# A change to a kernel

A Trainium2 kernel in Tile for eight cores. Each change is traced through the code before it is run; then its result is given, and at the end why.

## The inputs

From the reference program:

~~~python
kernel_name = 'mk_macaron_d2_jaxref_r8_9ea596'
~~~

The reference program's inputs, by name, type and shape, before any split over the cores:

~~~text
L0_attn_x: bfloat16 [32, 256, 128]
L0_attn_w_qkv: bfloat16 [384, 128]
L0_attn_w_proj: bfloat16 [128, 128]
L0_attn_b_proj: bfloat16 [128]
L0_ffn_W_r: bfloat16 [128, 128]
L0_ffn_W_k: bfloat16 [128, 128]
L0_ffn_W_v: bfloat16 [128, 128]
L0_ffn_mu_r: bfloat16 [128]
L0_ffn_mu_k: bfloat16 [128]
L1_attn_W_qkv: bfloat16 [128, 3072]
L1_attn_b_qkv: bfloat16 [3072]
L1_attn_W_out: bfloat16 [1024, 128]
L1_attn_b_out: bfloat16 [128]
L1_ffn_weight: bfloat16 [128, 128]
L1_ffn_alpha: bfloat16 [1]
L1_ffn_bias: bfloat16 [128]
~~~

## The kernel

This version passes the check below. Lines that stand in the diff are not repeated here, as marked.

~~~python
# ... lines 1 to 5 stand in the diff
F32 = mybir.dt.float32
BF16 = mybir.dt.bfloat16
ALU = mybir.AluOpType
ACT = mybir.ActivationFunctionType
AX = mybir.AxisListType
NB = 4
EPS = 1e-5
def input_shard_spec():
    return {"L0_attn_x": (("core_a", "core_b", "hbm"), None, None)}
def _consts():
    ident = np.eye(128, dtype=np.float32)
    pos = np.zeros((256, 64), np.float64)
    div = np.exp(np.arange(0, 64, 2) * -(np.log(10000.0) / 64))
    p = np.arange(256)[:, None]
    pos[:, 0::2] = np.sin(p * div)
    pos[:, 1::2] = np.cos(p * div)
    perm = np.concatenate([np.arange(0, 256, 2), np.arange(1, 256, 2)])
    posT = pos[perm].T.astype(np.float32)
    posT = np.concatenate([posT, posT], 0)
    return ident, posT
def kernel(tc, ins, outs):
    nc = tc.nc
    x_in = ins["L0_attn_x"]
    out = outs[0]
# ... lines 30 to 290 stand in the diff
                            nc.tensor.matmul(sps[a][:, kc, :], lhsT=kT[a * 64:(a + 1) * 64, c, kc * 128:(kc + 1) * 128],
                                             rhs=qT[a * 64:(a + 1) * 64, c, :], start=True, stop=True)
                    for a in range(2):
# ... lines 294 to 310 stand in the diff
                for c in range(8):
                    nc.tensor.transpose(ot_ps[:, c, :], on[:, t, c * 128:(c + 1) * 128], ident[:])
                ot = wk.tile([128, 8, 128], BF16, name="ot", tag="ot", bufs=2)
# ... lines 314 to 332 stand in the diff
~~~

## The check

Each version is built for the chip and then run in the instruction-level simulator with its race detector on. The run must end, and the outputs must be finite and agree with the reference within bounds. A version can fail by a data race, a semaphore race, a deadlock, NaN or inf, wrong values, a read of memory that it has not written, or a refusal by the build. The simulator fills memory that was never written with NaN and refuses most reads of bytes that still belong to an earlier tile. Tile gives a tile its slot at its first write; tiles of one tag take their slots in the order in which the code first writes them, while other ready work may be reordered; a deadlock over slots is found when the kernel is built.

## Change 1, to the kernel above

~~~diff
--- before.py
+++ after.py
@@ -1,5 +1,6 @@
 import numpy as np
 import ml_dtypes
+from contextlib import ExitStack
 import concourse.bass as bass
 import concourse.tile as tile
 from concourse import mybir
@@ -30,261 +31,297 @@
     ident_np, pos_np = _consts()
     ident_d = nc.inline_tensor(ident_np.astype(ml_dtypes.bfloat16), name="c_ident")
     pos_d = nc.inline_tensor(pos_np, name="c_pos")
-    from contextlib import ExitStack
     with ExitStack() as es:
         cst = es.enter_context(tc.sbuf_pool(name="cst", bufs=1))
-        wk = es.enter_context(tc.sbuf_pool(name="wk", bufs=2))
-        sm = es.enter_context(tc.sbuf_pool(name="sm", bufs=6))
-        pp = es.enter_context(tc.sbuf_pool(name="pp", bufs=8))
+        wk = es.enter_context(tc.sbuf_pool(name="wk", bufs=4))
+        sm = es.enter_context(tc.sbuf_pool(name="sm", bufs=8))
+        pp = es.enter_context(tc.sbuf_pool(name="pp", bufs=10))
         ps = es.enter_context(tc.psum_pool(name="ps", bufs=6))
         pso = es.enter_context(tc.psum_pool(name="pso", bufs=1))
         def pst(shape, dt=F32):
             return ps.tile(shape, dt, tag="g", name="g")
-        x = [cst.tile([128, 2, 128], F32, name=f"x{b}") for b in range(NB)]
-        xin = [cst.tile([128, 2, 128], BF16, name=f"xin{b}") for b in range(NB)]
-        ident = cst.tile([128, 128], BF16, name="ident")
-        nc.sync.dma_start(out=xin[0][:], in_=x_in[0].rearrange("(p t) c -> p t c", t=2))
+        def ct(shape, dt, name):
+            return cst.tile(shape, dt, name=name)
+        x = [ct([128, 2, 128], F32, f"x{b}") for b in range(NB)]
+        xin = [ct([128, 2, 128], BF16, f"xin{b}") for b in range(NB)]
+        ident = ct([128, 128], BF16, "ident")
+        mhalf = ct([128, 2], F32, "mhalf")
+        nc.gpsimd.memset(mhalf[:], -0.5)
+        def load_x(eng, b):
+            eng.dma_start(out=xin[b][:], in_=x_in[b].rearrange("(p t) c -> p t c", t=2))
+        def load(eng, shape, name, src, dt=BF16):
+            t = ct(shape, dt, name)
+            eng.dma_start(out=t[:], in_=src)
+            return t
+        load_x(nc.sync, 0)
         nc.scalar.dma_start(out=ident[:], in_=ident_d[:, :])
-        wr_n = cst.tile([128, 128], BF16, name="wr_n")
-        wk_n = cst.tile([128, 128], BF16, name="wk_n")
-        wv_n = cst.tile([128, 128], BF16, name="wv_n")
-        nc.scalar.dma_start(out=wr_n[:], in_=ins["L0_ffn_W_r"][:, :])
-        nc.sync.dma_start(out=wk_n[:], in_=ins["L0_ffn_W_k"][:, :])
-        mu = cst.tile([128, 2], BF16, name="mu")
+        wk_n = load(nc.sync, [128, 128], "wk_n", ins["L0_ffn_W_k"][:, :])
+        wr_n = load(nc.scalar, [128, 128], "wr_n", ins["L0_ffn_W_r"][:, :])
+        mu = ct([128, 2], BF16, "mu")
+        nc.gpsimd.dma_start(out=mu[:, 1:2], in_=ins["L0_ffn_mu_k"][:].rearrange("(c o) -> c o", o=1))
         nc.gpsimd.dma_start(out=mu[:, 0:1], in_=ins["L0_ffn_mu_r"][:].rearrange("(c o) -> c o", o=1))
-        nc.gpsimd.dma_start(out=mu[:, 1:2], in_=ins["L0_ffn_mu_k"][:].rearrange("(c o) -> c o", o=1))
-        nc.sync.dma_start(out=wv_n[:], in_=ins["L0_ffn_W_v"][:, :])
-        nc.sync.dma_start(out=xin[1][:], in_=x_in[1].rearrange("(p t) c -> p t c", t=2))
-        wqkv0 = cst.tile([128, 3, 128], BF16, name="wqkv0")
-        nc.scalar.dma_start(out=wqkv0[:], in_=ins["L0_attn_w_qkv"][:, :].rearrange("(g h) c -> h g c", g=3))
-        wp_n = cst.tile([128, 128], BF16, name="wp_n")
-        nc.scalar.dma_start(out=wp_n[:], in_=ins["L0_attn_w_proj"][:, :])
-        nc.sync.dma_start(out=xin[2][:], in_=x_in[2].rearrange("(p t) c -> p t c", t=2))
-        nc.sync.dma_start(out=xin[3][:], in_=x_in[3].rearrange("(p t) c -> p t c", t=2))
-        bp_bc = cst.tile([128, 128], BF16, name="bp_bc")
-        nc.gpsimd.dma_start(out=bp_bc[:], in_=ins["L0_attn_b_proj"][:].partition_broadcast(128))
-        tw_n = cst.tile([128, 128], BF16, name="tw_n")
-        nc.sync.dma_start(out=tw_n[:], in_=ins["L1_ffn_weight"][:, :])
-        al_bc = cst.tile([128, 1], BF16, name="al_bc")
-        nc.gpsimd.dma_start(out=al_bc[:], in_=ins["L1_ffn_alpha"][:].partition_broadcast(128))
-        fb_bc = cst.tile([128, 128], BF16, name="fb_bc")
-        nc.gpsimd.dma_start(out=fb_bc[:], in_=ins["L1_ffn_bias"][:].partition_broadcast(128))
-        w1 = cst.tile([128, 3072], BF16, name="w1")
-        nc.sync.dma_start(out=w1[:], in_=ins["L1_attn_W_qkv"][:, :])
-        bq_n = cst.tile([24, 128], BF16, name="bq_n")
-        nc.sync.dma_start(out=bq_n[:], in_=ins["L1_attn_b_qkv"][:].rearrange("(a p) -> a p", p=128))
-        wo = cst.tile([128, 8, 128], BF16, name="wo")
-        nc.sync.dma_start(out=wo[:], in_=ins["L1_attn_W_out"][:, :].rearrange("(a p) e -> p a e", p=128))
-        bo_bc = cst.tile([128, 128], BF16, name="bo_bc")
-        nc.gpsimd.dma_start(out=bo_bc[:], in_=ins["L1_attn_b_out"][:].partition_broadcast(128))
-        posT = cst.tile([128, 256], F32, name="posT")
-        nc.sync.dma_start(out=posT[:], in_=pos_d[:, :])
-        mhalf = cst.tile([128, 2], F32, name="mhalf")
-        nc.gpsimd.memset(mhalf[:], -0.5)
-        ones_f = cst.tile([128, 128], F32, name="ones_f")
-        nc.gpsimd.memset(ones_f[:], 1.0)
-        vt = [cst.tile([128, 2, 16, 65], BF16, name=f"vt{b}") for b in range(NB)]
-        for b in range(NB):
-            nc.gpsimd.memset(vt[b][:, :, :, 64:65], 1.0)
-        xtz = [cst.tile([128, 2, 130], BF16, name=f"xtz{b}") for b in range(NB)]
+        load_x(nc.sync, 1)
+        wv_n = load(nc.scalar, [128, 128], "wv_n", ins["L0_ffn_W_v"][:, :])
+        load_x(nc.sync, 2)
+        load_x(nc.sync, 3)
+        wqkv0 = load(nc.sync, [128, 3, 128], "wqkv0", ins["L0_attn_w_qkv"][:, :].rearrange("(g h) c -> h g c", g=3))
+        wp_n = load(nc.sync, [128, 128], "wp_n", ins["L0_attn_w_proj"][:, :])
+        bp_bc = load(nc.sync, [128, 128], "bp_bc", ins["L0_attn_b_proj"][:].partition_broadcast(128))
+        tw_n = load(nc.sync, [128, 128], "tw_n", ins["L1_ffn_weight"][:, :])
+        al_bc = load(nc.sync, [128, 1], "al_bc", ins["L1_ffn_alpha"][:].partition_broadcast(128))
+        fb_bc = load(nc.sync, [128, 128], "fb_bc", ins["L1_ffn_bias"][:].partition_broadcast(128))
+        bq_n = load(nc.sync, [24, 128], "bq_n", ins["L1_attn_b_qkv"][:].rearrange("(a p) -> a p", p=128))
+        w1 = load(nc.sync, [128, 3072], "w1", ins["L1_attn_W_qkv"][:, :])
+        posT = load(nc.sync, [128, 256], "posT", pos_d[:, :], F32)
+        wo = load(nc.sync, [128, 8, 128], "wo", ins["L1_attn_W_out"][:, :].rearrange("(a p) e -> p a e", p=128))
+        bo_bc = load(nc.sync, [128, 128], "bo_bc", ins["L1_attn_b_out"][:].partition_broadcast(128))
+        vt = [ct([128, 2, 16, 65], BF16, f"vt{b}") for b in range(NB)]
+        xtz = [ct([128, 2, 130], BF16, f"xtz{b}") for b in range(NB)]
         for b in range(NB):
             nc.gpsimd.memset(xtz[b][:, 1, 0:2], 0.0)
-        omu = cst.tile([128, 4], F32, name="omu")
-        nc.vector.tensor_copy(out=omu[:, 0:2], in_=mu[:])
-        nc.vector.tensor_scalar(out=omu[:, 2:4], in0=mu[:], scalar1=-1.0, scalar2=1.0, op0=ALU.mult, op1=ALU.add)
+        mine = ct([128, NB, 256], BF16, "mine")
+        every = ct([128, 8, NB, 256], BF16, "every")
+        rall = ct([128, NB, 4, 2, 4], F32, "rall")
+        W = {}
         def transposed(src_ap):
             t = pst([128, 128], BF16)
             nc.tensor.transpose(t[:], src_ap, ident[:])
             return t
-        wT = {}
-        for nm, src, j in (("r", wr_n, 0), ("k", wk_n, 1)):
-            t = transposed(src[:])
-            a = cst.tile([128, 128], BF16, name=f"w{nm}a")
-            p = cst.tile([128, 128], BF16, name=f"w{nm}p")
-            nc.vector.tensor_scalar(out=a[:], in0=t[:], scalar1=omu[:, j:j + 1], scalar2=None, op0=ALU.mult)
-            nc.vector.tensor_scalar(out=p[:], in0=t[:], scalar1=omu[:, 2 + j:3 + j], scalar2=None, op0=ALU.mult)
-            wT[nm] = (a, p)
-        t = transposed(wv_n[:])
-        wvT = cst.tile([128, 128], BF16, name="wvT")
-        nc.vector.tensor_scalar(out=wvT[:], in0=t[:], scalar1=0.25, scalar2=None, op0=ALU.mult)
-        t = pst([128, 128])
-        nc.tensor.matmul(t[:], lhsT=wqkv0[:, 0, :], rhs=wqkv0[:, 1, :], start=True, stop=True)
-        Am = cst.tile([128, 128], BF16, name="Am")
-        nc.vector.tensor_scalar(out=Am[:], in0=t[:], scalar1=float(1.0 / np.sqrt(np.float32(8))), scalar2=None, op0=ALU.mult)
-        t = transposed(wqkv0[:, 2, :])
-        wv0T = cst.tile([128, 128], BF16, name="wv0T")
-        nc.vector.tensor_copy(out=wv0T[:], in_=t[:])
-        t = pst([128, 128], BF16)
-        wp_perm = cst.tile([128, 2, 64], BF16, name="wp_perm")
-        nc.gpsimd.tensor_copy(out=wp_perm[:], in_=wp_n[:].rearrange("e (i t) -> e t i", t=2))
-        nc.tensor.transpose(t[:], wp_perm.rearrange("e t i -> e (t i)"), ident[:])
-        wpT = cst.tile([128, 128], BF16, name="wpT")
-        nc.vector.tensor_copy(out=wpT[:], in_=t[:])
-        asum = cst.tile([128, 1], F32, name="asum")
-        nc.vector.tensor_reduce(out=asum[:], in_=tw_n[:], axis=AX.X, op=ALU.add, apply_absolute_value=True)
-        t = pst([128, 1])
-        nc.tensor.matmul(t[:], lhsT=ones_f[:], rhs=asum[:], start=True, stop=True)
-        dl = cst.tile([128, 2], F32, name="dl")
-        nc.vector.tensor_scalar(out=dl[:, 0:1], in0=t[:], scalar1=1.0 / 16384.0, scalar2=0.7, op0=ALU.mult, op1=ALU.mult)
-        nc.vector.tensor_scalar(out=dl[:, 1:2], in0=dl[:, 0:1], scalar1=-1.0, scalar2=None, op0=ALU.mult)
-        tneg = cst.tile([128, 128], BF16, name="tneg")
-        tter = cst.tile([128, 128], BF16, name="tter")
-        nc.vector.tensor_scalar(out=tneg[:], in0=tw_n[:], scalar1=dl[:, 1:2], scalar2=None, op0=ALU.is_lt)
-        nc.vector.scalar_tensor_tensor(out=tter[:], in0=tw_n[:], scalar=dl[:, 0:1], in1=tneg[:], op0=ALU.is_gt, op1=ALU.subtract)
-        t = transposed(tter[:])
-        alf = cst.tile([128, 1], F32, name="alf")
-        nc.vector.tensor_scalar(out=alf[:], in0=al_bc[:], scalar1=0.5, scalar2=None, op0=ALU.mult)
-        weT = cst.tile([128, 128], BF16, name="weT")
-        nc.vector.tensor_scalar(out=weT[:], in0=t[:], scalar1=alf[:], scalar2=None, op0=ALU.mult)
-        fbh = cst.tile([128, 128], F32, name="fbh")
-        nc.gpsimd.tensor_scalar(out=fbh[:], in0=fb_bc[:], scalar1=0.5, scalar2=None, op0=ALU.mult)
-        t = pst([128, 24], BF16)
-        nc.tensor.transpose(t[:], bq_n[:], ident[0:24, 0:24])
-        bqT = cst.tile([128, 24], F32, name="bqT")
-        nc.vector.tensor_copy(out=bqT[:], in_=t[:])
-        posb = cst.tile([128, 8, 256], F32, name="posb")
-        for c in range(8):
-            nc.gpsimd.tensor_scalar(out=posb[:, c, :], in0=posT[:], scalar1=bqT[:, 8 + c:9 + c], scalar2=None, op0=ALU.add)
-        bvb = cst.tile([128, 8, 128], BF16, name="bvb")
-        nc.gpsimd.tensor_copy(out=bvb[:], in_=bqT[:, 16:24].unsqueeze(2).to_broadcast([128, 8, 128]))
-        t = pst([128, 128])
-        for c in range(8):
-            nc.tensor.matmul(t[:], lhsT=bvb[:, c, :], rhs=wo[:, c, :], start=(c == 0), stop=(c == 7))
-        cvec = cst.tile([128, 128], F32, name="cvec")
-        nc.vector.tensor_tensor(out=cvec[:], in0=t[:], in1=bo_bc[:], op=ALU.add)
-        def bc2(ap):
-            return ap.unsqueeze(1).to_broadcast([128, 2, 128])
-        def ln(xb, tag, dest=None):
+        def setup_ffn0():
+            omu = ct([128, 4], F32, "omu")
+            nc.vector.tensor_copy(out=omu[:, 0:2], in_=mu[:])
+            nc.vector.tensor_scalar(out=omu[:, 2:4], in0=mu[:], scalar1=-1.0, scalar2=1.0, op0=ALU.mult, op1=ALU.add)
+            for nm, src, j in (("k", wk_n, 1), ("r", wr_n, 0)):
+                t = transposed(src[:])
+                a, p = ct([128, 128], BF16, f"w{nm}a"), ct([128, 128], BF16, f"w{nm}p")
+                nc.vector.tensor_scalar(out=a[:], in0=t[:], scalar1=omu[:, j:j + 1], scalar2=None, op0=ALU.mult)
+                nc.vector.tensor_scalar(out=p[:], in0=t[:], scalar1=omu[:, 2 + j:3 + j], scalar2=None, op0=ALU.mult)
+                W[nm] = (a, p)
+            t = transposed(wv_n[:])
+            wvT = ct([128, 128], BF16, "wvT")
+            nc.vector.tensor_scalar(out=wvT[:], in0=t[:], scalar1=0.25, scalar2=None, op0=ALU.mult)
+            W["v"] = wvT
+        def setup_rest():
+            t = pst([128, 128])
+            nc.tensor.matmul(t[:], lhsT=wqkv0[:, 0, :], rhs=wqkv0[:, 1, :], start=True, stop=True)
+            Am = ct([128, 128], BF16, "Am")
+            nc.vector.tensor_scalar(out=Am[:], in0=t[:], scalar1=float(1.0 / np.sqrt(np.float32(8))), scalar2=None, op0=ALU.mult)
+            t = transposed(wqkv0[:, 2, :])
+            wv0T = ct([128, 128], BF16, "wv0T")
+            nc.vector.tensor_copy(out=wv0T[:], in_=t[:])
+            W["A"], W["v0"] = Am, wv0T
+            yield
+            wp_perm = ct([128, 2, 64], BF16, "wp_perm")
+            nc.vector.tensor_copy(out=wp_perm[:], in_=wp_n[:].rearrange("e (i t) -> e t i", t=2))
+            t = transposed(wp_perm[:].rearrange("e t i -> e (t i)"))
+            wpT = ct([128, 128], BF16, "wpT")
+            nc.vector.tensor_copy(out=wpT[:], in_=t[:])
+            W["p"] = wpT
+            yield
+            ones_f = ct([128, 128], F32, "ones_f")
+            nc.gpsimd.memset(ones_f[:], 1.0)
+            asum = ct([128, 1], F32, "asum")
+            nc.vector.tensor_reduce(out=asum[:], in_=tw_n[:], axis=AX.X, op=ALU.add, apply_absolute_value=True)
+            t = pst([128, 1])
+            nc.tensor.matmul(t[:], lhsT=ones_f[:], rhs=asum[:], start=True, stop=True)
+            dl = ct([128, 2], F32, "dl")
+            nc.vector.tensor_scalar(out=dl[:, 0:1], in0=t[:], scalar1=1.0 / 16384.0, scalar2=0.7, op0=ALU.mult, op1=ALU.mult)
+            nc.vector.tensor_scalar(out=dl[:, 1:2], in0=dl[:, 0:1], scalar1=-1.0, scalar2=None, op0=ALU.mult)
+            yield
+            tneg, tter = ct([128, 128], BF16, "tneg"), ct([128, 128], BF16, "tter")
+            nc.vector.tensor_scalar(out=tneg[:], in0=tw_n[:], scalar1=dl[:, 1:2], scalar2=None, op0=ALU.is_lt)
+            nc.vector.scalar_tensor_tensor(out=tter[:], in0=tw_n[:], scalar=dl[:, 0:1], in1=tneg[:], op0=ALU.is_gt, op1=ALU.subtract)
+            t = transposed(tter[:])
+            alf = ct([128, 1], F32, "alf")
+            nc.vector.tensor_scalar(out=alf[:], in0=al_bc[:], scalar1=0.5, scalar2=None, op0=ALU.mult)
+            weT = ct([128, 128], BF16, "weT")
+            nc.vector.tensor_scalar(out=weT[:], in0=t[:], scalar1=alf[:], scalar2=None, op0=ALU.mult)
+            fbh = ct([128, 128], F32, "fbh")
+            nc.vector.tensor_scalar(out=fbh[:], in0=fb_bc[:], scalar1=0.5, scalar2=None, op0=ALU.mult)
+            W["e"], W["fb"] = weT, fbh
+            yield
+            t = pst([128, 24], BF16)
+            nc.tensor.transpose(t[:], bq_n[:], ident[0:24, 0:24])
+            bqT = ct([128, 24], F32, "bqT")
+            nc.vector.tensor_copy(out=bqT[:], in_=t[:])
+            posb = ct([128, 8, 256], F32, "posb")
+            W["bq"], W["pos"] = bqT, posb
+            for b in range(NB):
+                nc.gpsimd.memset(vt[b][:, :, :, 64:65], 1.0)
+            yield
+            for c in range(8):
+                nc.gpsimd.tensor_scalar(out=posb[:, c, :], in0=posT[:], scalar1=bqT[:, 8 + c:9 + c], scalar2=None, op0=ALU.add)
+                if c % 2:
+                    yield
+            bvb = ct([128, 8, 128], BF16, "bvb")
+            nc.gpsimd.tensor_copy(out=bvb[:], in_=bqT[:, 16:24].unsqueeze(2).to_broadcast([128, 8, 128]))
+            yield
+            t = pst([128, 128])
+            for c in range(8):
+                nc.tensor.matmul(t[:], lhsT=bvb[:, c, :], rhs=wo[:, c, :], start=(c == 0), stop=(c == 7))
+            cvec = ct([128, 128], F32, "cvec")
+            nc.vector.tensor_tensor(out=cvec[:], in0=t[:], in1=bo_bc[:], op=ALU.add)
+            W["cv"] = cvec
+        def bc2(t):
+            return t[:].unsqueeze(1).to_broadcast([128, 2, 128])
+        def ln(xb, dest):
             st = sm.tile([128, 2, 6], F32, name="st", tag="st")
             mv = sm.tile([128, 2, 2], F32, name="mv", tag="mv")
             ve = sm.tile([128, 2], F32, name="ve", tag="ve")
             rs = sm.tile([128, 2], F32, name="rs", tag="rs")
-            xh = wk.tile([128, 2, 128], BF16, name="xh", tag="xh", bufs=4)
+            xh = wk.tile([128, 2, 128], BF16, name="xh", tag="xh")
             for t in range(2):
                 nc.vector.bn_stats(out=st[:, t, :], in_=xb[:, t, :])
             for t in range(2):
                 nc.vector.bn_aggr(out=mv[:, t, :], in_=st[:, t, :])
             nc.vector.tensor_scalar(out=ve[:], in0=mv[:, :, 1], scalar1=EPS, scalar2=None, op0=ALU.add)
+            yield
             nc.gpsimd.tensor_tensor(out=rs[:], in0=ve[:], in1=mhalf[:], op=ALU.pow)
+            yield
             for t in range(2):
                 nc.vector.tensor_scalar(out=xh[:, t, :], in0=xb[:, t, :], scalar1=mv[:, t, 0:1], scalar2=rs[:, t:t + 1],
                                         op0=ALU.subtract, op1=ALU.mult)
             t_ps = pst([128, 2, 128], BF16)
             for t in range(2):
                 nc.tensor.transpose(t_ps[:, t, :], xh[:, t, :], ident[:])
-            return t_ps
+            yield
+            nc.scalar.copy(out=dest, in_=t_ps[:])
         def ffn0(b):
-            t_ps = ln(x[b], "f")
             xt = xtz[b]
-            nc.scalar.copy(out=xt[:, :, 2:130], in_=t_ps[:])
+            yield from ln(x[b], xt[:, :, 2:130])
             ev, od, pv = xt[:, 0, 2:130], xt[:, 1, 2:130], xt[:, 1, 1:129]
-            r_ps = pst([128, 2, 128])
             k_ps = pst([128, 2, 128])
-            wra, wrp = wT["r"]
-            wka, wkp = wT["k"]
+            (wra, wrp), (wka, wkp), wvT = W["r"], W["k"], W["v"]
             nc.tensor.matmul(k_ps[:, :, :], lhsT=wka[:], rhs=xt[:, :, 2:130], start=True, stop=False)
             nc.tensor.matmul(k_ps[:, 1, :], lhsT=wkp[:], rhs=ev, start=False, stop=False)
             nc.tensor.matmul(k_ps[:, 0, :], lhsT=wkp[:], rhs=pv, start=False, stop=True)
+            r_ps = pst([128, 2, 128])
             nc.tensor.matmul(r_ps[:, 0, :], lhsT=ev, rhs=wra[:], start=True, stop=False)
             nc.tensor.matmul(r_ps[:, 0, :], lhsT=pv, rhs=wrp[:], start=False, stop=True)
             nc.tensor.matmul(r_ps[:, 1, :], lhsT=od, rhs=wra[:], start=True, stop=False)
             nc.tensor.matmul(r_ps[:, 1, :], lhsT=ev, rhs=wrp[:], start=False, stop=True)
-            kr = wk.tile([128, 2, 128], BF16, name="kr", tag="kr", bufs=4)
+            yield
+            kr = wk.tile([128, 2, 128], BF16, name="kr", tag="kr")
             nc.scalar.activation(out=kr[:], in_=k_ps[:], func=ACT.Relu)
-            ka = wk.tile([128, 2, 128], BF16, name="ka", tag="ka", bufs=4)
+            ka = wk.tile([128, 2, 128], BF16, name="ka", tag="ka")
             nc.vector.tensor_tensor(out=ka[:], in0=kr[:], in1=kr[:], op=ALU.mult)
-            th = wk.tile([128, 2, 128], F32, name="th", tag="th", bufs=4)
+            th = wk.tile([128, 2, 128], F32, name="th", tag="th")
             nc.scalar.activation(out=th[:], in_=r_ps[:], func=ACT.Tanh, scale=0.5)
+            yield
             v_ps = pst([128, 2, 128])
             for t in range(2):
                 nc.tensor.matmul(v_ps[:, t, :], lhsT=ka[:, t, :], rhs=wvT[:], start=True, stop=True)
-            tmp = wk.tile([128, 2, 128], F32, name="tmp", tag="tmp", bufs=4)
+            yield
+            tmp = wk.tile([128, 2, 128], F32, name="tmp", tag="tmp")
             nc.vector.scalar_tensor_tensor(out=tmp[:], in0=th[:], scalar=1.0, in1=v_ps[:], op0=ALU.add, op1=ALU.mult)
             nc.vector.tensor_tensor(out=x[b][:], in0=x[b][:], in1=tmp[:], op=ALU.add)
+            yield
         def attn0(b):
-            t_ps = ln(x[b], "a")
-            xt = wk.tile([128, 2, 128], BF16, name="xt", tag="xt", bufs=4)
-            nc.scalar.copy(out=xt[:], in_=t_ps[:])
-            xf = xt.rearrange("c t p -> c (t p)")
+            xt = wk.tile([128, 2, 128], BF16, name="xt", tag="xt")
+            yield from ln(x[b], xt[:])
+            xf = xt[:].rearrange("c t p -> c (t p)")
             nc.gpsimd.tensor_tensor(out=x[b][:], in0=x[b][:], in1=bc2(bp_bc), op=ALU.add)
             g_ps = pst([128, 2, 128])
-            nc.tensor.matmul(g_ps.rearrange("c t p -> c (t p)"), lhsT=Am[:], rhs=xf, start=True, stop=True)
-            gt = wk.tile([128, 2, 2, 64], BF16, name="gt", tag="gt", bufs=4)
-            nc.vector.tensor_copy(out=gt.rearrange("c u t i -> c t u i"), in_=g_ps.rearrange("c t (u i) -> c t u i", u=2))
+            nc.tensor.matmul(g_ps[:].rearrange("c t p -> c (t p)"), lhsT=W["A"][:], rhs=xf, start=True, stop=True)
+            yield
+            gt = wk.tile([128, 2, 2, 64], BF16, name="gt", tag="gt")
+            nc.vector.tensor_copy(out=gt[:].rearrange("c u t i -> c t u i"), in_=g_ps[:].rearrange("c t (u i) -> c t u i", u=2))
+            v_ps = pst([128, 2, 128])
+            for t in range(2):
+                nc.tensor.matmul(v_ps[:, t, :], lhsT=xt[:, t, :], rhs=W["v0"][:], start=True, stop=True)
+            yield
             s_ps = pst([128, 2, 256])
             for u in range(2):
                 nc.tensor.matmul(s_ps[:, u, :], lhsT=gt[:, u].rearrange("c t i -> c (t i)"), rhs=xf, start=True, stop=True)
-            v_ps = pst([128, 2, 128])
-            for t in range(2):
-                nc.tensor.matmul(v_ps[:, t, :], lhsT=xt[:, t, :], rhs=wv0T[:], start=True, stop=True)
+            v0 = wk.tile([128, 2, 128], BF16, name="v0", tag="v0")
+            nc.scalar.copy(out=v0[:], in_=v_ps[:])
+            yield
             nm = sm.tile([128, 2], F32, name="nm", tag="nm")
             nc.vector.tensor_reduce(out=nm[:], in_=s_ps[:], axis=AX.X, op=ALU.max, negate=True)
+            yield
             den = sm.tile([128, 2], F32, name="den", tag="den")
-            pr = wk.tile([128, 2, 256], BF16, name="pr", tag="pr", bufs=3)
+            pr = wk.tile([128, 2, 256], BF16, name="pr", tag="pr")
             for u in range(2):
                 nc.scalar.activation(out=pr[:, u, :], in_=s_ps[:, u, :], func=ACT.Exp, bias=nm[:, u:u + 1],
                                      accum_out=den[:, u:u + 1])
-            v0 = wk.tile([128, 2, 128], BF16, name="v0", tag="v0", bufs=3)
-            nc.scalar.copy(out=v0[:], in_=v_ps[:])
+            yield
             pt_ps = pst([128, 2, 2, 128], BF16)
-            for kc in range(2):
-                for u in range(2):
+            for u in range(2):
+                for kc in range(2):
                     nc.tensor.transpose(pt_ps[:, kc, u, :], pr[:, u, kc * 128:(kc + 1) * 128], ident[:])
-            pt = wk.tile([128, 2, 2, 128], BF16, name="pt", tag="pt", bufs=3)
+            yield
+            pt = wk.tile([128, 2, 2, 128], BF16, name="pt", tag="pt")
             nc.vector.tensor_copy(out=pt[:], in_=pt_ps[:])
             rd = sm.tile([128, 2], F32, name="rd", tag="rd")
             nc.vector.reciprocal(out=rd[:], in_=den[:])
+            yield
             o_ps = pst([128, 2, 128])
             for u in range(2):
                 for kc in range(2):
                     nc.tensor.matmul(o_ps[:, u, :], lhsT=pt[:, kc, u, :], rhs=v0[:, kc, :], start=(kc == 0), stop=(kc == 1))
-            on = wk.tile([128, 2, 128], BF16, name="on", tag="on", bufs=3)
-            nc.vector.tensor_tensor(out=on[:], in0=o_ps[:], in1=rd.unsqueeze(2).to_broadcast([128, 2, 128]), op=ALU.mult)
+            yield
+            on = wk.tile([128, 2, 128], BF16, name="on", tag="on")
+            nc.vector.tensor_tensor(out=on[:], in0=o_ps[:], in1=rd[:].unsqueeze(2).to_broadcast([128, 2, 128]), op=ALU.mult)
+            yield
             y_ps = pst([128, 2, 128])
             for u in range(2):
-                nc.tensor.matmul(y_ps[:, u, :], lhsT=on[:, u, :], rhs=wpT[:], start=True, stop=True)
+                nc.tensor.matmul(y_ps[:, u, :], lhsT=on[:, u, :], rhs=W["p"][:], start=True, stop=True)
+            yield
             nc.vector.tensor_tensor(out=x[b][:], in0=y_ps[:], in1=x[b][:], op=ALU.add)
+            yield
         def ffn1(b, dest):
-            t_ps = ln(x[b], "g")
-            xt = wk.tile([128, 2, 128], BF16, name="xt", tag="xt", bufs=4)
-            nc.scalar.copy(out=xt[:], in_=t_ps[:])
-            nc.gpsimd.tensor_tensor(out=x[b][:], in0=x[b][:], in1=bc2(fbh), op=ALU.add)
+            xt = wk.tile([128, 2, 128], BF16, name="xt", tag="xt")
+            yield from ln(x[b], xt[:])
+            nc.gpsimd.tensor_tensor(out=x[b][:], in0=x[b][:], in1=bc2(W["fb"]), op=ALU.add)
             y_ps = pst([128, 2, 128])
             for t in range(2):
-                nc.tensor.matmul(y_ps[:, t, :], lhsT=xt[:, t, :], rhs=weT[:], start=True, stop=True)
+                nc.tensor.matmul(y_ps[:, t, :], lhsT=xt[:, t, :], rhs=W["e"][:], start=True, stop=True)
+            yield
             nc.vector.tensor_tensor(out=dest, in0=y_ps[:], in1=x[b][:], op=ALU.add)
-        rall = cst.tile([128, NB, 4, 2, 4], F32, name="rall")
+            yield
+        x1t = {}
+        def chain(b):
+            yield from ffn0(b)
+            yield from attn0(b)
+            yield from ffn0(b)
+            yield from ffn1(b, x[b][:])
+            xt = wk.tile([128, 2, 128], BF16, name="xt1", tag="xt1")
+            x1t[b] = xt
+            yield from ln(x[b], xt[:])
+            nc.gpsimd.tensor_tensor(out=x[b][:], in0=x[b][:], in1=bc2(W["cv"]), op=ALU.add)
         def attn1(b):
-            t_ps = ln(x[b], "b")
-            xt = wk.tile([128, 2, 128], BF16, name="xt1", tag="xt1", bufs=2)
-            nc.scalar.copy(out=xt[:], in_=t_ps[:])
-            xf = xt.rearrange("c t p -> c (t p)")
-            nc.gpsimd.tensor_tensor(out=x[b][:], in0=x[b][:], in1=bc2(cvec), op=ALU.add)
+            xt = x1t[b]
+            xf = xt[:].rearrange("c t p -> c (t p)")
             qT = wk.tile([128, 8, 256], BF16, name="qT", tag="qT", bufs=2)
             kT = wk.tile([128, 8, 256], BF16, name="kT", tag="kT", bufs=2)
             v = vt[b]
             on = wk.tile([128, 2, 1024], BF16, name="on1", tag="on1", bufs=2)
-            for c2 in range(4):
+            bqT, posb = W["bq"], W["pos"]
+            Ps = {}
+            def proj(i):
                 q_ps = pst([128, 2, 256])
                 for j in range(2):
-                    c = 2 * c2 + j
+                    c = 2 * i + j
                     nc.tensor.matmul(q_ps[:, j, :], lhsT=w1[:, c * 128:(c + 1) * 128], rhs=xf, start=True, stop=True)
-                nc.vector.tensor_tensor(out=qT[:, 2 * c2:2 * c2 + 2, :], in0=q_ps[:],
-                                        in1=bqT[:, 2 * c2:2 * c2 + 2].unsqueeze(2).to_broadcast([128, 2, 256]), op=ALU.add)
+                nc.vector.tensor_tensor(out=qT[:, 2 * i:2 * i + 2, :], in0=q_ps[:],
+                                        in1=bqT[:, 2 * i:2 * i + 2].unsqueeze(2).to_broadcast([128, 2, 256]), op=ALU.add)
+                yield
                 k_ps = pst([128, 2, 256])
                 for j in range(2):
-                    c = 2 * c2 + j
+                    c = 2 * i + j
                     nc.tensor.matmul(k_ps[:, j, :], lhsT=w1[:, 1024 + c * 128:1024 + (c + 1) * 128], rhs=xf, start=True, stop=True)
-                nc.vector.tensor_tensor(out=kT[:, 2 * c2:2 * c2 + 2, :], in0=k_ps[:], in1=posb[:, 2 * c2:2 * c2 + 2, :], op=ALU.add)
-                if c2 % 2 == 0:
-                    h8 = c2 // 2
-                    for t in range(2):
-                        v_ps = pst([128, 512])
-                        nc.tensor.matmul(v_ps[:], lhsT=xt[:, t, :], rhs=w1[:, 2048 + h8 * 512:2048 + (h8 + 1) * 512], start=True, stop=True)
-                        nc.vector.tensor_copy(out=v[:, t, h8 * 8:(h8 + 1) * 8, 0:64], in_=v_ps.rearrange("p (h d) -> p h d", d=64))
-                P = []
+                nc.vector.tensor_tensor(out=kT[:, 2 * i:2 * i + 2, :], in0=k_ps[:], in1=posb[:, 2 * i:2 * i + 2, :], op=ALU.add)
+                yield
+            def vproj(h8):
+                for t in range(2):
+                    v_ps = pst([128, 512])
+                    nc.tensor.matmul(v_ps[:], lhsT=xt[:, t, :], rhs=w1[:, 2048 + h8 * 512:2048 + (h8 + 1) * 512], start=True, stop=True)
+                    nc.scalar.copy(out=v[:, t, h8 * 8:(h8 + 1) * 8, 0:64], in_=v_ps[:].rearrange("p (h d) -> p h d", d=64))
+                    yield
+            def scores(i):
+                P = Ps[i] = []
                 for j in range(2):
-                    c = 2 * c2 + j
+                    c = 2 * i + j
                     sps = [pst([128, 2, 256]) for _ in range(2)]
                     for kc in range(2):
                         for a in range(2):
@@ -294,17 +331,24 @@
                         p_t = pp.tile([128, 2, 256], BF16, name="P", tag="P")
                         nc.scalar.activation(out=p_t[:], in_=sps[a][:], func=ACT.Exp, scale=0.125)
                         P.append(p_t)
+                    yield
+            def pv(i):
+                P = Ps[i]
                 o_ps = pso.tile([128, 2, 512], F32, name="o", tag="o")
                 for t in range(2):
                     for h in range(4):
                         for kc in range(2):
                             nc.tensor.matmul(o_ps[:, t, h * 65:(h + 1) * 65], lhsT=P[h][:, kc, t * 128:(t + 1) * 128],
-                                             rhs=v[:, kc, c2 * 4 + h, :], start=(kc == 0), stop=(kc == 1))
+                                             rhs=v[:, kc, i * 4 + h, :], start=(kc == 0), stop=(kc == 1))
                 ov = o_ps[:, :, 0:260].rearrange("p t (h d) -> p t h d", d=65)
-                rc = rall[:, b, c2]
+                rc = rall[:, b, i]
                 nc.vector.reciprocal(out=rc, in_=ov[:, :, :, 64])
-                nc.vector.tensor_tensor(out=on[:, :, c2 * 256:(c2 + 1) * 256].rearrange("p t (h d) -> p t h d", d=64),
+                nc.vector.tensor_tensor(out=on[:, :, i * 256:(i + 1) * 256].rearrange("p t (h d) -> p t h d", d=64),
                                         in0=ov[:, :, :, 0:64], in1=rc.unsqueeze(3).to_broadcast([128, 2, 4, 64]), op=ALU.mult)
+                yield
+            for step in (proj(0), vproj(0), proj(1), scores(0), proj(2), scores(1), vproj(1), pv(0), proj(3), scores(2), pv(1),
+                         scores(3), pv(2), pv(3)):
+                yield from step
             y_ps = pst([128, 2, 128])
             for t in range(2):
                 ot_ps = pst([128, 8, 128], BF16)
@@ -314,19 +358,36 @@
                 nc.vector.tensor_copy(out=ot[:], in_=ot_ps[:])
                 for c in range(8):
                     nc.tensor.matmul(y_ps[:, t, :], lhsT=ot[:, c, :], rhs=wo[:, c, :], start=(c == 0), stop=(c == 7))
+                yield
             nc.vector.tensor_tensor(out=x[b][:], in0=y_ps[:], in1=x[b][:], op=ALU.add)
-        mine = cst.tile([128, NB, 256], BF16, name="mine")
-        every = cst.tile([128, 8, NB, 256], BF16, name="every")
+            yield
+        def finish(b):
+            yield from ffn1(b, mine[:, b, :].rearrange("p (t c) -> p t c", t=2))
+        def run(gens):
+            gens = list(gens)
+            while gens:
+                for g in list(gens):
+                    if next(g, StopIteration) is StopIteration:
+                        gens.remove(g)
+        def seq(*gs):
+            for g in gs:
+                yield from g
+        def wait(n, g):
+            for _ in range(n):
+                yield
+            yield from g
         for b in range(NB):
             nc.gpsimd.tensor_copy(out=x[b][:], in_=xin[b][:])
-            ffn0(b)
-            attn0(b)
-            ffn0(b)
-            ffn1(b, x[b][:])
-            attn1(b)
-            ffn1(b, mine[:, b, :].rearrange("p (t c) -> p t c", t=2))
+            if b == 0:
+                setup_ffn0()
+        def whole(b):
+            yield from chain(b)
+            yield from attn1(b)
+            yield from finish(b)
+        OFF = [0,0,0,0]
+        run([whole(0), setup_rest()] + [wait(OFF[b], whole(b)) for b in range(1, NB)])
         with tc.collective(replica_groups=[list(range(8))], shared_outs=[every[:]], sems=1) as cc:
             (recv,) = cc.sems
-            inc = cc.remote_dma_broadcast_einops(every[:], mine[:], remote_sem=recv, repeat="R p b f -> S p R b f")
+            cc.remote_dma_broadcast_einops(every[:], mine[:], remote_sem=recv, repeat="R p b f -> S p R b f")
             cc.wait_inc(recv, 16, acquire=[every[:]])
         nc.sync.dma_start(out=out[:, :, :].rearrange("(r b) (p t) c -> p r b (t c)", r=8, t=2), in_=every[:])
~~~

### Trace

1. Hunks in the diff's order.
   - Header: the `ExitStack` import moves to the top of the file.
   - Pools: `wk` goes from 2 to 4, `sm` from 6 to 8, `pp` from 8 to 10. `ps` stays at 6 and `pso` at 1.
   - Loads: helpers `ct`, `load` and `load_x`; several DMAs move between queues.
   - Setup: it splits into `setup_ffn0` and the generator `setup_rest`; weights pass through the dict `W`.
   - Stage functions become generators. Explicit `bufs=3` and `bufs=4` on `wk` tags fall away, giving 4.
   - `attn1`: `proj`, `vproj`, `scores` and `pv` run in a pipelined order. `qT`, `kT`, `on1` and `ot` keep `bufs=2`. `xt1` moves to `chain` with 4 slots.
   - Tail: `run` round-robins four `whole(b)` generators with `setup_rest`. The collective only loses the name `inc`.

2. Space. PSUM: tag `g` has 6 slots of one bank; the largest tile, `[128, 2, 256]` F32, is 2 KiB. `o` is `[128, 2, 512]` F32, two banks. 6 + 2 = 8 banks, which matches the eight the Trainium skill gives per partition. SBUF: the constants come to roughly 72 KiB per partition (`vt` 16.3, `every` 16, `posb` 8, `w1` 6). `wk` is about 56 KiB and `pp` 10 KiB. That is far below the roughly 208 KiB usable on trn2. No refusal for space.

3. Names through `W`. Is any key read before it is set? `setup_ffn0()` runs before `run`, so `k`, `r` and `v` exist. `setup_rest` is second in the list and sets `A` and `v0` in round 1. `attn0` reads `W["A"]` after nine or so rounds. `p`, `e`, `fb`, `bq` and `pos` come in rounds 2 to 5, and `cv` after four more yields from the `posb` loop and one after `bvb`, about round 11. `chain` reads `W["cv"]` only after two `ffn0`, one `attn0` and one `ffn1`. Every key is set earlier in program order.

4. Operands on new engines. `wp_perm` and `fbh` move from GpSimd to Vector, SBUF to SBUF. The `v_ps` copy moves to Scalar, which may read PSUM. GpSimd still gets only SBUF operands, among them `posb`, `bvb` and the `x[b]` additions. Legal.

5. How do the four chains interleave? `OFF = [0,0,0,0]`, so `wait` yields zero times before `yield from g`. `run` calls `next(g, ...)` once per generator per round. All four `whole(b)` have the same sequence of yields, so every round emits the same step for b = 0, 1, 2, 3. They enter `attn1` in the same round. `setup_rest` ended many rounds before, so it adds no `g` tiles there.

6. `ffn0`: k_ps and r_ps are both live across a yield. Four chains want 8 tiles of `g` against 6 slots. Does this lock? Tile 7 is k_ps(b3). Its slot needs one of the held `g` tiles released, for instance k_ps(b0), whose only reader is `nc.scalar.activation(out=kr[:], in_=k_ps[:], func=ACT.Relu)`. That reader stands later in the code, but it needs only k_ps(b0) and a `kr` slot, of which there are 4. It may be scheduled ahead of k_ps(b3). The same holds for r_ps and `th`, also 4 slots. No cycle.

7. `attn0`: s_ps is held across two yields. Its readers are the max reduction (`nm`, 8 slots) and Exp into `pr` (4 slots); neither needs a later `g` tile. g_ps drains to `gt`, v_ps to `v0`, pt_ps to `pt`, o_ps to `on`: 4 slots each, one per chain. Each drain can be scheduled early. No cycle.

8. `attn1`: tags with two slots and four chains. The lines are `qT = wk.tile([128, 8, 256], BF16, name="qT", tag="qT", bufs=2)` and the same for `kT`. Whole-chain order would have at most two generations alive; here four run in step. Question: can the reader of a held `g` tile need a later `g` tile?

   - Round A, `proj(0)` q: q_ps(b0) and q_ps(b1) drain into `qT` slots 0 and 1. q_ps(b2) is written to PSUM; its drain `nc.vector.tensor_tensor(out=qT[:, 2 * i:2 * i + 2, :], in0=q_ps[:], ...)` is the first write of the third `qT` and needs a slot. The slot is freed only by the last reader of qT(b0) or qT(b1), in `scores(3)`: the matmul with `rhs=qT[a * 64:(a + 1) * 64, c, :]`, c up to 7. q_ps(b2) and q_ps(b3) stay held. Held: 2.
   - Round B, `proj(0)` k: `kT` has two slots as well, and kT(b0) is read as `lhsT` up to `scores(3)`. k_ps(b2) and k_ps(b3) stay held. Held: 4.
   - Rounds C and D, `vproj(0)`: v_ps drains to `vt[b]`, a constant tile per b, so each frees. Two slots carry the eight tiles in turn. Held: 4.
   - Round E, `proj(1)` q: q_ps(b0) and q_ps(b1) drain into live `qT` tiles and free. q_ps(b2) and q_ps(b3) must be written to those tiles' unallocated `qT` destinations. Held: 6.
   - Round F, `proj(1)` k: k_ps(b0) is the next first write of `g`. All six slots are held.

9. Can reordering save it? Tiles of one tag are first written in code order, so k_ps(b0) of round F cannot precede the round E tiles, and the scores tiles `sps` of b0 cannot precede k_ps(b0). The cycle is: k_ps(b0, i=1) needs a `g` slot; every `g` slot waits on a `qT` or `kT` slot for b2 or b3; those wait on `scores(3)` of b0 or b1; those need `sps` tiles of `g` after k_ps(b0, i=1). No engine choice or ready-work reordering breaks it. The lines of `scores` that the diff does not show are printed with the kernel and cannot remove the need for later `g` tiles.

10. Remaining places. `on1` also has 2 slots for four chains, a second knot of the same kind but reached later. y_ps is held by all four chains across the `t` loop, 4 plus one ot_ps, within 6. `P` (10 slots) would be tight but is never reached. The collective keeps its `wait_inc(recv, 16, ...)`, and `inc` was unused in the printed lines.

11. Weighing. Space, operand legality and names close. The one certain fault is the slot cycle in `attn1`: two-slot `qT` and `kT` under four lockstep chains, with in-order first writes on the six `g` slots. It does not depend on timing, and it is found when the kernel is built, before any value exists. The forecast is a deadlock over slots.

Verdict before the run: it deadlocks (chance of passing: 3 in 100).

### Result

The version deadlocked.

~~~text
concourse.bass_interp.DeadlockException: Deadlock detected!
Tile qT_974 (needed by I-980, InstTensorTensor from kernel.py::306) is waiting for a slot of tag 'qT' (without tag= or offset=, a tile's tag is its name) of pool 'wk' (bufs=2); all of that tag's slots are held by qT_956, qT_965.
Tile kT_975 (needed by I-1001, InstTensorTensor from kernel.py::313) is waiting for a slot of tag 'kT' (without tag= or offset=, a tile's tag is its name) of pool 'wk' (bufs=2); all of that tag's slots are held by kT_957, kT_966.
Tile g_1046 (needed by I-1047, InstMatmult from kernel.py::312) is waiting for a slot of tag 'g' (without tag= or offset=, a tile's tag is its name) of pool 'ps' (bufs=6); all of that tag's slots are held by g_1002, g_1038, g_1042, g_977, g_986, g_998.
If the tiles on a line above must be live at the same time, raise bufs= for their tag or give some of them another tag.
Core 0, ins I-989, InstTensorTensor from kernel.py::306 deadlocked waiting for instruction I-980, InstTensorTensor from kernel.py::306 to start in instruction I-989
Core 0, ins I-1005, InstTensorTensor from kernel.py::313 deadlocked waiting for instruction I-1001, InstTensorTensor from kernel.py::313 to start in instruction I-1005
Core 0, ins I-1045, InstTensorTensor from kernel.py::306 deadlocked waiting for instruction I-980, InstTensorTensor from kernel.py::306 to start in instruction I-1045
Core 0, ins I-1048, InstMatmult from kernel.py::312 deadlocked waiting for instruction I-1047, InstMatmult from kernel.py::312 to start in instruction I-1048
Core 0, ins I-1049, InstTensorTensor from kernel.py::313 deadlocked waiting for instruction I-1048, InstMatmult from kernel.py::312 to complete in instruction I-1049
Core 0, ins I-1049, InstTensorTensor from kernel.py::313 deadlocked waiting for instruction I-1047, InstMatmult from kernel.py::312 to complete in instruction I-1049
[cut]
~~~

## Trying a fix

Steps 8 and 9 found it: qT_974 and kT_975 belong to b = 2, and g_1046 is the round F k_ps of b = 0, refused by six held `g` slots. The lockstep of `run` needs four slots for `qT`, `kT` and, by step 10, `on1`.

~~~diff
--- before.py
+++ after.py
@@ -293,8 +293,8 @@
             xt = x1t[b]
             xf = xt[:].rearrange("c t p -> c (t p)")
-            qT = wk.tile([128, 8, 256], BF16, name="qT", tag="qT", bufs=2)
-            kT = wk.tile([128, 8, 256], BF16, name="kT", tag="kT", bufs=2)
+            qT = wk.tile([128, 8, 256], BF16, name="qT", tag="qT", bufs=4)
+            kT = wk.tile([128, 8, 256], BF16, name="kT", tag="kT", bufs=4)
             v = vt[b]
-            on = wk.tile([128, 2, 1024], BF16, name="on1", tag="on1", bufs=2)
+            on = wk.tile([128, 2, 1024], BF16, name="on1", tag="on1", bufs=4)
             bqT, posb = W["bq"], W["pos"]
             Ps = {}
~~~

Each of four chains gets its own `qT`, `kT` and `on1`, so projection and `o` drains wait for no later `g` tile. The additions cost 24 KiB per partition, about 165 KiB in all. The hidden risk is `P`: round j = 0 takes eight slots and b0's j = 1 the last two, after which its `pv(0)` is ready, needs no `g` tile, and frees four. Ten just suffice if that work is reordered ahead. `y_ps` fits as step 10 says. Chance of passing: 85 in 100.

The patched version passed the check.

The pass confirms that four slots each for `qT`, `kT` and `on1`, with ten for `P`, let the check finish. The patch cures the fault and keeps the lockstep, giving up 24 KiB per partition; the patched version was not run on a chip. No run tested the `on1` line alone, so its need rests on the code. Unequal start offsets in `OFF` are another place to look.

## Why change 1 failed

First writes of one tag keep code order, so a tag's slots must cover the chains that hold it at once, unless its holders can finish without a later tile of a tag that the blocked chains fill or hold up in that order. Here they could not. Before the change, the loop wrote all of `attn1(b)` before the next b, so every reader that frees a two-slot tile stood ahead of the third tile's first write.

On a chip. The build stops while the instructions are being ordered, so no program exists and nothing reaches a chip.

The trace in hindsight. Steps 8 and 9 decided it, and their count of the held `g` tiles holds.

Step 2 puts `wk` too low at about 56 KiB: the twelve tags with four slots come to 32 KiB, `qT`, `kT` and `on1` with two slots to 24 and `ot` to 4, which is 60 KiB. Its conclusion that space suffices is not touched.

The first result bears out steps 6 and 7: it names no tile of those stages, and the block stands in `attn1`. The pass of the patched version bears out the rest of the chain, with `P` at ten slots, which step 10 called tight. The `on1` knot of step 10 was mended together with `qT` and `kT`, so no run showed it alone.

To carry over. When a per-batch loop becomes interleaved generators, count for each tag how many chains hold a tile at once under the actual start offsets, and check whether work blocked on a short tag fills, or holds up in first-write order, any tag that the slot holders still need to finish, as it filled the PSUM tag `g` here.
